# Selective-scan inner loop: dBu product moved to GpSimd in double-buffered SBUF, decay factors moved to a single PSUM tensor, with the waits and unit placement that go with it

A Trainium2 kernel in raw Bass, reviewed for correctness before it was run.

## The reference

~~~python
import numpy as np
import jax
import jax.numpy as jnp
def _softmax(x, axis=-1):
    return jax.nn.softmax(x, axis=axis)
def _gelu(x):
    return jax.nn.gelu(x, approximate=True)
def _silu(x):
    return jax.nn.silu(x)
def _sigmoid(x):
    return jax.nn.sigmoid(x)
def _layernorm(x, axis=-1, eps=1e-05):
    m = jnp.mean(x, axis=axis, keepdims=True)
    v = jnp.var(x, axis=axis, keepdims=True)
    return (x - m) / jnp.sqrt(v + eps)
def _scatter_add(tgt, idx, src, axis=0):
    return tgt.at[idx].add(src)
def _segment_sum(src, seg, n):
    return jax.ops.segment_sum(src, seg, n)
kernel_name = 'mk_prb_d2_jaxref_r8_ee508c'
def setup_inputs(seed: int=0):
    np.random.seed(seed)
    _w = jnp.asarray
    def _L0_attn_setup():
        import jax, jax.numpy as jnp
        import numpy as np
        from jax import lax
        H = 128
        EXPAND = 2
        I = EXPAND * H
        N = 16
        K = 4
        R = 64
        EPS = 1e-06
        B_SZ, L = (2, 128)
        def rmsnorm(x, w):
            v = jnp.mean(x.astype(jnp.float32) ** 2, axis=-1, keepdims=True)
            return w * (x * jax.lax.rsqrt(v + EPS)).astype(x.dtype)
        key = jax.random.key(seed)
        ks = jax.random.split(key, 10)
        s = 0.02
        inp = {'hidden_states': jax.random.normal(ks[0], (B_SZ, L, H), jnp.float32), 'in_proj_w': jax.random.normal(ks[1], (2 * I, H), jnp.float32) * s, 'conv_w': jax.random.normal(ks[2], (I, 1, K), jnp.float32) * s, 'conv_b': jnp.zeros((I,), jnp.float32), 'x_proj_w': jax.random.normal(ks[3], (R + 2 * N, I), jnp.float32) * s, 'dt_proj_w': jax.random.normal(ks[4], (I, R), jnp.float32) * s, 'dt_proj_b': jax.random.normal(ks[5], (I,), jnp.float32) * 0.1, 'dt_ln_w': jnp.ones((R,), jnp.float32), 'b_ln_w': jnp.ones((N,), jnp.float32), 'c_ln_w': jnp.ones((N,), jnp.float32), 'A_log': jnp.log(jnp.broadcast_to(jnp.arange(1, N + 1, dtype=jnp.float32)[None, :], (I, N))), 'D': jnp.ones((I,), jnp.float32), 'out_proj_w': jax.random.normal(ks[6], (H, I), jnp.float32) * s}
        return inp
    _L0_attn_in = _L0_attn_setup()
    def _L0_ffn_setup():
        import jax, jax.numpy as jnp
        import numpy as np
        D_MODEL = 128
        D_FF = 512
        NUM_EXPERTS = 8
        key = jax.random.key(seed)
        ks = jax.random.split(key, 8)
        scale_in = 1.0 / np.sqrt(D_MODEL)
        scale_ff = 1.0 / np.sqrt(D_FF)
        x = jax.random.normal(ks[0], (4, 256, D_MODEL), dtype=jnp.float32)
        gate_w = jax.random.uniform(ks[1], (NUM_EXPERTS, D_MODEL), jnp.float32, -scale_in, scale_in)
        gate_b = jax.random.uniform(ks[2], (NUM_EXPERTS,), jnp.float32, -scale_in, scale_in)
        expert_bias = jnp.zeros((NUM_EXPERTS,), dtype=jnp.float32)
        w1 = jax.random.uniform(ks[3], (NUM_EXPERTS, D_MODEL, D_FF), jnp.float32, -scale_in, scale_in)
        b1 = jax.random.uniform(ks[4], (NUM_EXPERTS, D_FF), jnp.float32, -scale_in, scale_in)
        w2 = jax.random.uniform(ks[5], (NUM_EXPERTS, D_FF, D_MODEL), jnp.float32, -scale_ff, scale_ff)
        b2 = jax.random.uniform(ks[6], (NUM_EXPERTS, D_MODEL), jnp.float32, -scale_ff, scale_ff)
        return {'x': x, 'gate_w': gate_w, 'gate_b': gate_b, 'expert_bias': expert_bias, 'w1': w1, 'b1': b1, 'w2': w2, 'b2': b2}
    _L0_ffn_in = _L0_ffn_setup()
    def _L1_attn_setup():
        import jax, jax.numpy as jnp
        import numpy as np
        import math
        EMBED_DIM = 128
        NUM_HEADS = 16
        HEAD_DIM = EMBED_DIM // NUM_HEADS
        WINDOW_SIZE = 64
        BATCH = 2
        SEQ_LEN = 256
        def _sliding_window_mask(seq_len: int, window_size: int) -> jnp.ndarray:
            i = jnp.arange(seq_len)[:, None]
            j = jnp.arange(seq_len)[None, :]
            allowed = jnp.abs(i - j) <= window_size // 2
            return jnp.where(allowed, 0.0, -jnp.inf).astype(jnp.float32)
        def _split_heads(t):
            b, s, d = t.shape
            return t.reshape(b, s, NUM_HEADS, HEAD_DIM).transpose(0, 2, 1, 3)
        key = jax.random.key(seed)
        ks = jax.random.split(key, 9)
        s = 1.0 / math.sqrt(EMBED_DIM)
        inp = {'x': jax.random.normal(ks[0], (BATCH, SEQ_LEN, EMBED_DIM), dtype=jnp.float32), 'Wq': jax.random.normal(ks[1], (EMBED_DIM, EMBED_DIM), dtype=jnp.float32) * s, 'bq': jnp.zeros((EMBED_DIM,), dtype=jnp.float32), 'Wk': jax.random.normal(ks[2], (EMBED_DIM, EMBED_DIM), dtype=jnp.float32) * s, 'bk': jnp.zeros((EMBED_DIM,), dtype=jnp.float32), 'Wv': jax.random.normal(ks[3], (EMBED_DIM, EMBED_DIM), dtype=jnp.float32) * s, 'bv': jnp.zeros((EMBED_DIM,), dtype=jnp.float32), 'Wo': jax.random.normal(ks[4], (EMBED_DIM, EMBED_DIM), dtype=jnp.float32) * s, 'bo': jnp.zeros((EMBED_DIM,), dtype=jnp.float32)}
        return inp
    _L1_attn_in = _L1_attn_setup()
    def _L1_ffn_setup():
        import jax, jax.numpy as jnp
        import numpy as np
        DIM = 128
        HIDDEN = 384
        SCALE = 1.0 / 127.0
        def _dequant(w_int, dtype):
            return w_int.astype(dtype) * jnp.asarray(SCALE, dtype)
        key = jax.random.key(seed)
        k_x, k_g, k_u, k_d = jax.random.split(key, 4)
        x = jax.random.normal(k_x, (4, 256, DIM), dtype=jnp.float32)
        w_gate = jax.random.randint(k_g, (HIDDEN, DIM), -127, 128, dtype=jnp.int32)
        w_up = jax.random.randint(k_u, (HIDDEN, DIM), -127, 128, dtype=jnp.int32)
        w_down = jax.random.randint(k_d, (DIM, HIDDEN), -127, 128, dtype=jnp.int32)
        return {'x': x, 'w_gate': w_gate, 'w_up': w_up, 'w_down': w_down}
    _L1_ffn_in = _L1_ffn_setup()
    _d = {'L0_attn_hidden_states': _L0_attn_in['hidden_states'], 'L0_attn_in_proj_w': _L0_attn_in['in_proj_w'], 'L0_attn_conv_w': _L0_attn_in['conv_w'], 'L0_attn_conv_b': _L0_attn_in['conv_b'], 'L0_attn_x_proj_w': _L0_attn_in['x_proj_w'], 'L0_attn_dt_proj_w': _L0_attn_in['dt_proj_w'], 'L0_attn_dt_proj_b': _L0_attn_in['dt_proj_b'], 'L0_attn_dt_ln_w': _L0_attn_in['dt_ln_w'], 'L0_attn_b_ln_w': _L0_attn_in['b_ln_w'], 'L0_attn_c_ln_w': _L0_attn_in['c_ln_w'], 'L0_attn_A_log': _L0_attn_in['A_log'], 'L0_attn_D': _L0_attn_in['D'], 'L0_attn_out_proj_w': _L0_attn_in['out_proj_w'], 'L0_ffn_gate_w': _L0_ffn_in['gate_w'], 'L0_ffn_gate_b': _L0_ffn_in['gate_b'], 'L0_ffn_expert_bias': _L0_ffn_in['expert_bias'], 'L0_ffn_w1': _L0_ffn_in['w1'], 'L0_ffn_b1': _L0_ffn_in['b1'], 'L0_ffn_w2': _L0_ffn_in['w2'], 'L0_ffn_b2': _L0_ffn_in['b2'], 'L1_attn_Wq': _L1_attn_in['Wq'], 'L1_attn_bq': _L1_attn_in['bq'], 'L1_attn_Wk': _L1_attn_in['Wk'], 'L1_attn_bk': _L1_attn_in['bk'], 'L1_attn_Wv': _L1_attn_in['Wv'], 'L1_attn_bv': _L1_attn_in['bv'], 'L1_attn_Wo': _L1_attn_in['Wo'], 'L1_attn_bo': _L1_attn_in['bo'], 'L1_ffn_w_gate': _L1_ffn_in['w_gate'], 'L1_ffn_w_up': _L1_ffn_in['w_up'], 'L1_ffn_w_down': _L1_ffn_in['w_down']}
    _x0 = _d['L0_attn_hidden_states']
    _d['L0_attn_hidden_states'] = jax.random.normal(jax.random.fold_in(jax.random.key(seed), 1), (8, 512, 128), dtype=_x0.dtype)
    del _x0
    return _d
def reference(L0_attn_hidden_states, L0_attn_in_proj_w, L0_attn_conv_w, L0_attn_conv_b, L0_attn_x_proj_w, L0_attn_dt_proj_w, L0_attn_dt_proj_b, L0_attn_dt_ln_w, L0_attn_b_ln_w, L0_attn_c_ln_w, L0_attn_A_log, L0_attn_D, L0_attn_out_proj_w, L0_ffn_gate_w, L0_ffn_gate_b, L0_ffn_expert_bias, L0_ffn_w1, L0_ffn_b1, L0_ffn_w2, L0_ffn_b2, L1_attn_Wq, L1_attn_bq, L1_attn_Wk, L1_attn_bk, L1_attn_Wv, L1_attn_bv, L1_attn_Wo, L1_attn_bo, L1_ffn_w_gate, L1_ffn_w_up, L1_ffn_w_down):
    def _L0_attn_ref(hidden_states, in_proj_w, conv_w, conv_b, x_proj_w, dt_proj_w, dt_proj_b, dt_ln_w, b_ln_w, c_ln_w, A_log, D, out_proj_w):
        import jax, jax.numpy as jnp
        import numpy as np
        from jax import lax
        H = 128
        EXPAND = 2
        I = EXPAND * H
        N = 16
        K = 4
        R = 64
        EPS = 1e-06
        B_SZ, L = (2, 128)
        def rmsnorm(x, w):
            v = jnp.mean(x.astype(jnp.float32) ** 2, axis=-1, keepdims=True)
            return w * (x * jax.lax.rsqrt(v + EPS)).astype(x.dtype)
        b, l, _ = hidden_states.shape
        proj = hidden_states @ in_proj_w.T
        hs, gate = (proj[..., :I], proj[..., I:])
        x = jnp.transpose(hs, (0, 2, 1))
        x = lax.conv_general_dilated(x, conv_w, (1,), [(1, 2)], feature_group_count=I, dimension_numbers=('NCH', 'OIH', 'NCH'))
        x = x + conv_b[None, :, None]
        u = jax.nn.silu(jnp.transpose(x, (0, 2, 1)))
        x_dbl = u @ x_proj_w.T
        dt = rmsnorm(x_dbl[..., :R], dt_ln_w)
        Bm = rmsnorm(x_dbl[..., R:R + N], b_ln_w)
        Cm = rmsnorm(x_dbl[..., R + N:], c_ln_w)
        dt = jax.nn.softplus(dt @ dt_proj_w.T + dt_proj_b)
        A = -jnp.exp(A_log)
        dA = jnp.exp(dt[..., None] * A)
        dBu = (dt * u)[..., None] * Bm[:, :, None, :]
        def step(h, inp):
            dA_t, dBu_t = inp
            h = dA_t * h + dBu_t
            return (h, h)
        h0 = jnp.zeros((b, I, N), jnp.float32)
        _, h_seq = lax.scan(step, h0, (jnp.transpose(dA, (1, 0, 2, 3)), jnp.transpose(dBu, (1, 0, 2, 3))))
        y = jnp.einsum('lbin,bln->bli', h_seq, Cm)
        y = y + u * D
        y = y * jax.nn.silu(gate)
        return y @ out_proj_w.T
    def _L0_ffn_ref(x, gate_w, gate_b, expert_bias, w1, b1, w2, b2):
        import jax, jax.numpy as jnp
        import numpy as np
        D_MODEL = 128
        D_FF = 512
        NUM_EXPERTS = 8
        gate_logits = jnp.einsum('bsd,ed->bse', x, gate_w) + gate_b + expert_bias
        top_idx = jnp.argmax(gate_logits, axis=-1)
        out = jnp.zeros_like(x)
        for e in range(NUM_EXPERTS):
            mask = (top_idx == e)[..., None].astype(x.dtype)
            h = jax.nn.relu(jnp.einsum('bsd,df->bsf', x, w1[e]) + b1[e])
            y = jnp.einsum('bsf,fd->bsd', h, w2[e]) + b2[e]
            out = out + mask * y
        return out
    def _L1_attn_ref(x, Wq, bq, Wk, bk, Wv, bv, Wo, bo):
        import jax, jax.numpy as jnp
        import numpy as np
        import math
        EMBED_DIM = 128
        NUM_HEADS = 16
        HEAD_DIM = EMBED_DIM // NUM_HEADS
        WINDOW_SIZE = 64
        BATCH = 2
        SEQ_LEN = 256
        def _sliding_window_mask(seq_len: int, window_size: int) -> jnp.ndarray:
            i = jnp.arange(seq_len)[:, None]
            j = jnp.arange(seq_len)[None, :]
            allowed = jnp.abs(i - j) <= window_size // 2
            return jnp.where(allowed, 0.0, -jnp.inf).astype(jnp.float32)
        def _split_heads(t):
            b, s, d = t.shape
            return t.reshape(b, s, NUM_HEADS, HEAD_DIM).transpose(0, 2, 1, 3)
        b, s, d = x.shape
        q = _split_heads(x @ Wq + bq)
        k = _split_heads(x @ Wk + bk)
        v = _split_heads(x @ Wv + bv)
        scores = jnp.einsum('bhqd,bhkd->bhqk', q, k) / math.sqrt(HEAD_DIM)
        scores = scores + _sliding_window_mask(s, WINDOW_SIZE)
        probs = jax.nn.softmax(scores, axis=-1)
        attn = jnp.einsum('bhqk,bhkd->bhqd', probs, v)
        attn = attn.transpose(0, 2, 1, 3).reshape(b, s, d)
        return attn @ Wo + bo
    def _L1_ffn_ref(x, w_gate, w_up, w_down):
        import jax, jax.numpy as jnp
        import numpy as np
        DIM = 128
        HIDDEN = 384
        SCALE = 1.0 / 127.0
        def _dequant(w_int, dtype):
            return w_int.astype(dtype) * jnp.asarray(SCALE, dtype)
        wg = _dequant(w_gate, x.dtype)
        wu = _dequant(w_up, x.dtype)
        wd = _dequant(w_down, x.dtype)
        gate = jnp.einsum('bsd,hd->bsh', x, wg)
        up = jnp.einsum('bsd,hd->bsh', x, wu)
        h = jax.nn.silu(gate) * up
        return jnp.einsum('bsh,dh->bsd', h, wd)
    x = L0_attn_hidden_states
    xn = _layernorm(x, axis=-1)
    x = x + _L0_attn_ref(xn, L0_attn_in_proj_w, L0_attn_conv_w, L0_attn_conv_b, L0_attn_x_proj_w, L0_attn_dt_proj_w, L0_attn_dt_proj_b, L0_attn_dt_ln_w, L0_attn_b_ln_w, L0_attn_c_ln_w, L0_attn_A_log, L0_attn_D, L0_attn_out_proj_w) + _L0_ffn_ref(xn, L0_ffn_gate_w, L0_ffn_gate_b, L0_ffn_expert_bias, L0_ffn_w1, L0_ffn_b1, L0_ffn_w2, L0_ffn_b2)
    xn = _layernorm(x, axis=-1)
    x = x + _L1_attn_ref(xn, L1_attn_Wq, L1_attn_bq, L1_attn_Wk, L1_attn_bk, L1_attn_Wv, L1_attn_bv, L1_attn_Wo, L1_attn_bo) + _L1_ffn_ref(xn, L1_ffn_w_gate, L1_ffn_w_up, L1_ffn_w_down)
    return x
_drawn_inputs = setup_inputs
def setup_inputs(seed=0):
    import zlib
    import numpy as np
    out = dict(_drawn_inputs(seed))
    spreads = {'L0_attn_conv_b': (0.0, 0.543),
     'L0_attn_dt_ln_w': (1.0, 0.6),
     'L0_attn_b_ln_w': (1.0, 0.6),
     'L0_attn_c_ln_w': (1.0, 0.6),
     'L0_attn_D': (1.0, 0.6),
     'L0_ffn_expert_bias': (0.0, 0.1),
     'L1_attn_bq': (0.0, 0.8),
     'L1_attn_bk': (0.0, 2.0),
     'L1_attn_bv': (0.0, 2.0),
     'L1_attn_bo': (0.0, 2.0)}
    factors = {'L0_attn_in_proj_w': 3.955,
     'L0_attn_conv_w': 8.0,
     'L0_attn_x_proj_w': 7.174,
     'L0_attn_dt_proj_w': 8.0,
     'L0_attn_dt_proj_b': 8.0,
     'L0_attn_A_log': 8.0,
     'L0_attn_out_proj_w': 3.776,
     'L1_attn_Wq': 8.0,
     'L1_attn_Wk': 8.0,
     'L1_attn_Wv': 8.0,
     'L1_attn_Wo': 8.0,
     'L0_ffn_b1': 3.54,
     'L0_ffn_b2': 2.875}
    for name, (base, spread) in spreads.items():
        noise = np.random.default_rng([zlib.crc32(name.encode()), seed]).standard_normal(out[name].shape)
        drawn = base * np.exp(spread * noise) if base else spread * noise
        out[name] = jnp.asarray(drawn.astype(out[name].dtype))
    for name, factor in factors.items():
        out[name] = (out[name] * factor).astype(out[name].dtype)
    return out
~~~

## The kernel before

This version passed the check below.

Parts that the change does not touch are left out, as marked.

~~~python
from contextlib import ExitStack
import numpy as np
import concourse.bass as bass
from concourse import mybir
F32 = mybir.dt.float32
BF16 = mybir.dt.bfloat16
I32 = mybir.dt.int32
U32 = mybir.dt.uint32
ALU = mybir.AluOpType
ACT = mybir.ActivationFunctionType
AX_X = mybir.AxisListType.X
P = 128
B, L, H = 8, 512, 128
NT = L // P
I, N, R, KC = 256, 16, 64, 4
NH = I // P
E, FF = 8, 512
FC = FF // P
HEADS, HD = 16, 8
WIN = 32
GQ = 32
G = L // GQ
KW = GQ + 2 * WIN
RG = 4
HID = 384
HC = HID // P
LN_EPS = 1e-5
RMS_EPS = 1e-6
NEG = -1e30
XW = R + 2 * N
TT = B * NT
MG = 4
NM = -(-(TT + E - 1) // MG) * MG
PACK = {}
# ... lines 35 to 43 left out
PACK_W = _at
ROUTE_SLOTS, ROUTE_TILES = 22, 25
RING = 4
MOE_BANKS = 3
WX_RING = 5
WX_B1, WX_W2, WX_B2 = FF, FF + FC, FF + FC + FC * H
WX = WX_B2 + H
CONSTS, FFN_CONSTS = 18, 20
MOE_AT = 4
SLOTS = 28
ATTN_AT = 10
FFN_AT = {12: 0, 16: 1, 20: 2}
PRE_AT = {0: ["xnT"], 1: ["hs0"], 2: ["hs1"], 3: ["conv0", "zg0"], 4: ["conv1", "sg0"], 5: ["conv2", "zg1"],
          6: ["conv3", "sg1"], 8: ["u"], 9: ["xdbl"], 10: ["ss"], 12: ["xdr"], 13: ["bc"], 15: ["dtT"],
          18: ["dtp0"], 19: ["drl0", "dtp1"], 21: ["drl1"], 22: ["de"], 23: ["dw"], 24: ["dln"], 25: ["dt"],
          26: ["dtu"], 27: ["start"]}
LAYER1_AT = {2: ["out"], 3: ["outT0", "outT1", "x1c"], 4: ["ln_a"], 5: ["ln_b"], 6: ["q", "k"], 7: ["v0", "v1"],
             8: ["v2", "v3"]}
FINISH_AT = {0: ["attnT"], 1: ["fin"], 2: ["finT0", "finT1"]}
def plan():
    slots = []
    for slot in range(SLOTS):
# ... lines 66 to 75 left out
        if n is not None:
            units.append(("scan", "step", n))
        if 3 <= g <= G + 1 and g % 2:
            units.append(("attn", "averages", g - 2))
# ... lines 80 to 94 left out
        if n is not None:
            units.append(("scan", "spread", n))
        slots.append(units)
    return slots
PLAN_AT = plan()
PLAN = [unit for units in PLAN_AT for unit in units]
LEAD = [("stats", 0), ("stats", 1), ("norm", 0), ("stats", 2), ("norm", 1)]
# ... lines 102 to 131 left out
EARLY_AT = early()
# ... lines 133 to 153 left out
def program(nc, hidden, pack, wx_d, ffn_d, xn_d, xs_d, ys_d, bc_d, out):
    ctx = ExitStack()
    with ctx:
        def sb(name, shape, dt=F32):
            return ctx.enter_context(nc.sbuf_tensor(name, shape, dt))
        def bank(name):
            return ctx.enter_context(nc.psum_tensor(name, [P, 512], F32))
        def sem(name):
            return ctx.enter_context(nc.semaphore(name))
# ... lines 163 to 191 left out
        ss = sb("ss", [P, NT, 3])
        ms = sb("ms", [P, NT, 3])
        rr = sb("rr", [P, NT, 3])
        xdr = sb("xdr", [P, NT, XW])
        xdn = sb("xdn", [P, NT, XW])
        dtT = sb("dtT", [XW, L])
        bcr = [sb(f"bcr{k}", [P, 2, L]) for k in range(RING)]
        dc = sb("dc", [P, NH, L])
        z = [sb(f"z{k}", [P, NH, L]) for k in range(2)]
        th = sb("th", [P, NH, L])
        tg = sb("tg", [P, NH, L])
        dt = [sb(f"dt{k}", [P, NH, L])[:] for k in range(2)]
        dtu = [sb(f"dtu{k}", [P, NH, L])[:] for k in range(2)]
        sg = [sb(f"sg{k}", [P, NH, L])[:] for k in range(2)]
        drl_all = sb("drl", [P, NH, L])
        drl = drl_all[:]
        dab, de, dw, dln = z[0][:], z[1][:], th[:], tg[:]
        yg = dtu
        dA = [sb(f"dA{k}", [P, NH, L]) for k in range(2)]
        rbuf = sb("rbuf", [P, NH, L])
        hst = [sb(f"hst{k}", [P, NH, L]) for k in range(2)]
        hc = [sb(f"hc{k}", [P, NH, L]) for k in range(2)]
        logits = rbuf[:, 0, 0:TT * E].rearrange("p (t e) -> p t e", e=E)
        leq = rbuf[:, 0, TT * E:2 * TT * E].rearrange("p (t e) -> p t e", e=E)
        lcand = rbuf[:, 1, 0:TT * E].rearrange("p (t e) -> p t e", e=E)
        lmax = sb("lmax", [P, TT])
        onehot = sb("onehot", [P, TT, E], BF16)
        ones_t = sb("ones_t", [P, TT * E])
        cnt = sb("cnt", [P, E])
        cnt_i = sb("cnt_i", [P, E], I32)
        padded = sb("padded", [P, E])
        pad_end = sb("pad_end", [P, E])
        off = sb("off", [P, E])
        slot_f = sb("slot_f", [P, TT])
        slot_u = sb("slot_u", [P, TT], U32)
        slot_b = sb("slot_b", [P, NT], U32)
        tile_f = sb("tile_f", [P, NM])
# ... lines 229 to 257 left out
        k_flat = kT[:].rearrange("p r t -> p (r t)")
        v_flat = vw_all[:].rearrange("p g r d -> p (g r d)")
        xna = [(k_flat if k < 4 else v_flat)[:, k % 4 * L:(k % 4 + 1) * L].rearrange("p (j d) -> p j d", d=H)
               for k in range(B)]
        by_expert = [t[:].rearrange("p j d -> p (j d)")[:, k * TT * E:(k + 1) * TT * E]
                     .rearrange("p (e t) -> p e t", e=E) for t in (x1r, xn1) for k in range(2)]
        tot, upto, slot_e = by_expert[0:3]
        tile_cmp = qT[:, 0:NM * E].rearrange("p (t e) -> p t e", e=E)
        q_flat = qbd[:].rearrange("p g h q -> p (g h q)")
        a_flat = attn_all[:].rearrange("p g r h d -> p (g r h d)")
        p_flat = pT_all[:].rearrange("p k q -> p (k q)")
        wx = [t[:, 0:WX] for t in (q_flat, a_flat, p_flat, k_flat, v_flat)]
        xg = [t[:, 3 * L:4 * L].rearrange("p (j d) -> p j d", d=H) for t in (q_flat, a_flat)]
        xgT = [p_flat[:, 3 * L + k * P:3 * L + (k + 1) * P] for k in range(MOE_BANKS)]
        h_T = [fh[:, k, :] for k in range(MOE_BANKS)]
        ys = [y_out[:], fsg[:].rearrange("p (j d) -> p j d", d=H)]
        work = [bank("work0"), bank("work1")]
        work1 = bank("work1_l1")
        dBu = ctx.enter_context(nc.psum_tensor("dBu", [P, NH, L], F32))
        y_bank = [bank("y_bank0"), bank("y_bank1")]
        more = bank("more")
        bank0 = work[0]
        bank1 = [work[1], work1, more]
        gates2d = more[:, 0:TT * E]
        gates_bank = gates2d.rearrange("p (t e) -> p t e", e=E)
        rank2d, tot_bank = y_bank[0][:, 0:TT * E], y_bank[1][:, 0:TT * E]
        rank_bank = rank2d
        moe_bank = bank1
        s_pack, s_ffn = sem("pack_in"), sem("ffn_in")
        s_const = sem("const_ready")
        s_constp = sem("constp_ready")
        s_expa = sem("expa_ready")
        s_xin, s_xres, s_out = sem("x_in_landed"), sem("x_res_landed"), sem("out_stored")
        s_full0 = sem("work_full")
        s_free0 = sem("bank0_free")
        s_full1 = sem("work_l1_full")
        s_free1 = [sem(f"bank1_{k}_free") for k in range(3)]
# ... lines 295 to 325 left out
        s_dt = sem("dt_ready")
        s_dtu = sem("dtu_ready")
        s_bcd = sem("bc_rows_stored")
        s_bcr = [sem(f"bc_ring{k}_in") for k in range(RING)]
        s_dA, s_dBu, s_h, s_hc = sem("dA_ready"), sem("dBu_ready"), sem("h_ready"), sem("hc_ready")
        s_ys = sem("y_summed")
        s_yg = sem("yg_ready")
# ... lines 333 to 335 left out
        s_nmax, s_rden, s_attn, s_fth = sem("nmax_ready"), sem("rden_ready"), sem("attn_ready"), sem("ffn_tanh_ready")
        block = ctx.enter_context(nc.Block())
        def seq(dram, b):
            if isinstance(b, int):
# ... lines 340 to 394 left out
        def _(sp):
# ... lines 396 to 441 left out
            def bc_rows(b, n):
                before(sp, s_hc, b * N + n - RING + 1)
                rows = bc_d[b:b + 1].rearrange("o (k n) t -> o n k t", k=2)
                sp.dma_start(bcr[n % RING][:], rows[:, n, :, :].to_broadcast([P, 2, L])).then_inc(s_bcr[n % RING], 16)
            def body(it, par):
                for name, k, b in units(it):
                    early(name, k)
# ... lines 449 to 451 left out
                    if name == "start":
                        sp.wait_ge(s_bcd, b * 16 + 16)
                        for n in range(RING - 1):
                            bc_rows(b, n)
                    if name == "spread" and k + RING - 1 < N:
                        bc_rows(b, k + RING - 1)
                    if name == "xnT" and (not isinstance(b, int) or b + 1 < B):
                        full0(sp, b, "xnT")
# ... lines 460 to 465 left out
                    if name == "rows":
                        before(sp, s_x1c, b)
                        sp.dma_start(x_res[:], seq(hidden, b)).then_inc(s_xres, 16)
            for name, k in LEAD:
                early(name, k)
            for it in range(-1, B + 2):
                body(it, it % 2)
            sp.wait_ge(s_out, 16 * B)
        @block.vector
        def _(dve):
            v = nc.vector
            v.memset(minus_half[:], -0.5).then_inc(s_const, 1)
            v.memset(one[:], 1.0).then_inc(s_const, 1)
            v.memset(hs[:], 0.0).then_inc(s_const, 1)
            v.memset(xn1T[:], 0.0).then_inc(s_const, 1)
            v.memset(onesb[:], 1.0).then_inc(s_const, 1)
            v.memset(ones_t[:], 1.0).then_inc(s_const, 1)
            for k in range(2):
                v.memset(dA[k][:], 0.0).then_inc(s_const, 1)
            dve.wait_ge(s_const, 1)
            def stats_of(k):
                dve.wait_ge(s_xa[k % 4], k // 4 * 16 + 16)
                s = k % 2 * NT
                for j in range(NT):
                    v.bn_stats(stats[:, s + j, :], xa[k % 4][:, j, :]).then_inc(s_astat, 1)
                dve.wait_ge(s_astat, k * 9 + 4)
                before(dve, s_arstd, k - 1)
                v.memset(tick[:], 0.0)
                for j in range(NT):
                    v.bn_aggr(mv[:, s + j, :], stats[:, s + j, :]).then_inc(s_astat, 1)
                dve.wait_ge(s_astat, k * 9 + 8)
                v.tensor_scalar(var_e[:, s:s + NT], mv[:, s:s + NT, 1], LN_EPS, None, ALU.add).then_inc(s_astat, 1)
            def norm_of(k):
                dve.wait_ge(s_arstd, k + 1)
                s = k % 2 * NT
                for j in range(NT):
                    v.tensor_scalar(xna[k][:, j, :], xa[k % 4][:, j, :], mv[:, s + j, 0:1], rstd[:, s + j:s + j + 1],
# ... lines 503 to 506 left out
            a = PACK["conv_w"][0]
            v.tensor_scalar(half_c[:], pk[:, a:a + NH * (KC + 1)], 0.5, None, ALU.mult).then_inc(s_const, 1)
            a = PACK["in_proj"][0]
            v.tensor_scalar(pk[:, a + I:a + 2 * I], pk[:, a + I:a + 2 * I], 0.5, None, ALU.mult).then_inc(s_const, 1)
            v.tensor_copy(identb[:], pc("ident")).then_inc(s_const, 1)
            v.tensor_copy(bandb[:], pc("band").rearrange("p (v k) -> p v k", v=3).unsqueeze(2)
                          .to_broadcast([P, 3, RG, KW])).then_inc(s_const, 1)
            v.tensor_copy(belowb[:], pc("below")).then_inc(s_const, 1)
            for h in range(NH):
                v.tensor_scalar(diag_d[:, h, :], pc("ident"), pc("d")[:, h:h + 1], None, ALU.mult).then_inc(s_const, 1)
            v.tensor_tensor(gate_row[:], pc("gate_b"), pc("expert_b"), ALU.add).then_inc(s_const, 1)
            v.tensor_scalar(bq_s[:], pc("bq"), float(HD) ** -0.5, None, ALU.mult).then_inc(s_const, 1)
            dve.wait_ge(s_expa, 1)
            v.tensor_scalar(neg_a[:], exp_a[:].rearrange("p (h n) -> p h n", h=NH), -1.0, None, ALU.mult).then_inc(s_const, 1)
            dve.wait_ge(s_ffn, 16)
            v.tensor_scalar(ffn[:], ffn_i, 1.0 / 127.0, None, ALU.mult).then_inc(s_const, 1)
            dve.wait_ge(s_const, FFN_CONSTS - 1)
            v.tensor_scalar(ffn[:, 0, :], ffn[:, 0, :], 0.5, None, ALU.mult).then_inc(s_const, 1)
            dve.wait_ge(s_const, FFN_CONSTS)
            route_no = [0]
            def routed(ins):
# ... lines 528 to 530 left out
            def pick():
                dve.wait_ge(s_agate, B)
                dve.wait_ge(s_zero, 16)
                routed(v.tensor_tensor(logits, gates_bank, gate_row[:].unsqueeze(1).to_broadcast([P, TT, E]), ALU.add))
                routed(v.tensor_reduce(lmax[:], logits, AX_X, ALU.max))
                routed(v.tensor_tensor(leq, logits, lmax[:].unsqueeze(2).to_broadcast([P, TT, E]), ALU.is_equal))
                routed(v.scalar_tensor_tensor(lcand, leq, -100.0, pc("expert_no").unsqueeze(1).to_broadcast([P, TT, E]),
                                              ALU.mult, ALU.add))
                routed(v.tensor_reduce(lmax[:], lcand, AX_X, ALU.min))
                routed(v.tensor_tensor(onehot[:], lcand, lmax[:].unsqueeze(2).to_broadcast([P, TT, E]), ALU.is_equal))
            def place():
                dve.wait_ge(s_count, 1)
# ... lines 543 to 554 left out
                routed(v.tensor_tensor(slot_e, upto, rank_bank.rearrange("p (t e) -> p e t", e=E), ALU.add))
                routed(v.tensor_tensor(slot_e, slot_e, off[:].unsqueeze(2).to_broadcast([P, E, TT]), ALU.add))
                routed(v.tensor_tensor(slot_e, slot_e, onehot[:].rearrange("p t e -> p e t"), ALU.mult))
                routed(v.tensor_reduce(slot_f[:], slot_e.rearrange("p e t -> p t e"), AX_X, ALU.add))
                routed(v.tensor_copy(slot_u[:], slot_f[:]))
                slots_at = route_no[0]
                routed(v.tensor_tensor(tile_cmp, pad_end[:].unsqueeze(1).to_broadcast([P, NM, E]),
                                       pc("tile_at").unsqueeze(2).to_broadcast([P, NM, E]), ALU.is_le))
                routed(v.tensor_reduce(tile_f[:], tile_cmp, AX_X, ALU.add))
                routed(v.tensor_scalar(tile_e[:], tile_f[:], float(E - 1), None, ALU.min))
# ... lines 565 to 567 left out
                    stats_of(k)
                elif name == "norm":
                    norm_of(k)
                elif name == "pick":
                    pick()
                elif name == "place":
                    place()
                elif name == "add":
                    r, j = divmod(k, MG)
                    dve.wait_ge(s_mdn, k + 1)
                    if j == 0 and r >= 2:
                        dve.wait_ge(s_yst[r % 2], 16 * (r // 2))
                    v.tensor_tensor(ys[r % 2][:, j, :], moe_bank[k % MOE_BANKS][:, 0:H],
                                    wx[k % WX_RING][:, WX_B2:WX], ALU.add).then_inc(s_myc, 1)
                elif name == "clear":
                    v.memset(kT[:], 0.0).then_inc(s_clear, 1)
                    v.memset(vw, 1.0).then_inc(s_clear, 1)
            def step(n, b, par):
                if n == 0:
                    dve.wait_ge(s_dtu, b + 1)
                dve.wait_ge(s_bcr[n % RING], (b * (N // RING) + n // RING) * 16 + 16)
                before(dve, s_h, b * N + n)
                v.tensor_tensor(dBu[:], dtu[par], bcr[n % RING][:, 0:1, :].to_broadcast([P, NH, L]),
                                ALU.mult).then_inc(s_dBu, 1)
                dve.wait_ge(s_dBu, b * N + n + 1)
                dve.wait_ge(s_dA, (b * N + n + 1) * NH)
                before(dve, s_hc, b * N + n - 1)
                v.tensor_tensor_scan(hst[n % 2][:].rearrange("p h t -> p (h t)"),
                                     dA[n % 2][:].rearrange("p h t -> p (h t)"),
                                     dBu[:].rearrange("p h t -> p (h t)"), 0.0,
                                     ALU.mult, ALU.add).then_inc(s_h, 1)
            def conv(k, b):
                for h in range(NH):
                    src = hs[:, h, k:k + L]
                    w = half_c[:, h * KC + k:h * KC + k + 1]
                    if k == 0:
                        done0(dve, b, f"hs{h}")
                        before(dve, s_de, b)
                        v.tensor_scalar(z[0][:, h, :], src, w, half_c[:, NH * KC + h:NH * KC + h + 1],
                                        ALU.mult, ALU.add).then_inc(s_conv, 1)
                    else:
                        dve.wait_ge(s_conv, b * NH * KC + (k - 1) * NH + h + 1)
                        v.scalar_tensor_tensor(z[k % 2][:, h, :], src, w, z[(k - 1) % 2][:, h, :],
                                               ALU.mult, ALU.add).then_inc(s_conv, 1)
            def pre(name, b, par):
                if name.startswith("conv"):
                    conv(int(name[4:]), b)
                elif name in ("sg0", "sg1"):
                    h = int(name[2:])
                    dve.wait_ge(s_tg, b * NH + h + 1)
                    before(dve, s_yg, (b - 1) * NH)
                    v.scalar_tensor_tensor(sg[par][:, h, :], tg[:, h, :], 1.0, bank0[:],
                                           ALU.add, ALU.mult).then_inc(s_free0, 1)
                elif name == "u":
# ... lines 622 to 626 left out
                elif name == "ss":
# ... lines 628 to 630 left out
                    dve.wait_ge(s_ss, b * 5 + 3)
                    v.tensor_tensor(ms[:], ss[:], pc("rms_n").unsqueeze(1).to_broadcast([P, NT, 3]),
                                    ALU.mult).then_inc(s_ss, 1)
                    dve.wait_ge(s_ss, b * 5 + 4)
                    v.tensor_scalar(ms[:], ms[:], RMS_EPS, None, ALU.add).then_inc(s_ss, 1)
                elif name == "xdr":
# ... lines 637 to 639 left out
                    for k, (a, w) in enumerate(((0, R), (R, N), (R + N, N))):
                        last = v.tensor_tensor(xdr[:, :, a:a + w], xd[:, :, a:a + w],
                                               rr[:, :, k:k + 1].to_broadcast([P, NT, w]), ALU.mult)
                        last.then_inc(s_free0 if k == 2 else s_xdr, 1)
                elif name in ("drl0", "drl1"):
# ... lines 645 to 648 left out
                elif name == "dw":
# ... lines 650 to 652 left out
                    v.scalar_tensor_tensor(dc[:], dw, -1.0, de, ALU.add, ALU.subtract).then_inc(s_dc, 1)
                elif name == "dt":
                    dve.wait_ge(s_dc, b * 2 + 1)
                    dve.wait_ge(s_dln, b + 1)
                    v.tensor_tensor(dc[:], dln, dc[:], ALU.subtract).then_inc(s_dc, 1)
                    dve.wait_ge(s_dc, b * 2 + 2)
                    done0(dve, b, "dtp1")
                    v.tensor_tensor(dt[par], dc[:], drl, ALU.add).then_inc(s_dt, 1)
                elif name == "dtu":
                    dve.wait_ge(s_dt, b + 1)
                    dve.wait_ge(s_u, b * NH + NH)
                    if not isinstance(b, int) or b >= 2:
                        full1(dve, b - 2, "out")
                    v.tensor_tensor(dtu[par], dt[par], u[:], ALU.mult).then_inc(s_dtu, 1)
            def layer1(name, k, b, par):
                if name == "y_end":
                    dve.wait_ge(s_ys, b * (N + 1) + N + 1)
                    for h in range(NH):
                        v.tensor_tensor(dtu[par][:, h, :], y_bank[h][:], sg[par][:, h, :], ALU.mult).then_inc(s_yg, 1)
                elif name in ("outT0", "outT1"):
                    c = int(name[4:])
# ... lines 674 to 699 left out
                elif name == "averages":
# ... lines 701 to 709 left out
                    for j in range(4):
                        q = slice(32 * j, 32 * j + 32)
                        last = v.tensor_tensor(attn[:, k - 1:k + 1, :, j, :], o[q, :, :, HD * j:HD * j + HD],
                                               rden[q, :, :].unsqueeze(3).to_broadcast([32, 2, RG, HD]), ALU.mult)
                        last.then_inc(free1(key) if j == 3 else s_attn, 1)
                elif name == "ffn":
# ... lines 716 to 721 left out
                elif name in ("finT0", "finT1"):
                    c = int(name[4:])
                    full1(dve, b, name)
                    v.tensor_tensor(y_out[:, 2 * c:2 * c + 2, :], x1r[:, 2 * c:2 * c + 2, :],
                                    w1k(name)[:, 0:2 * P].rearrange("p (j d) -> p j d", j=2),
                                    ALU.add).then_inc(free1(name), 1)
            def body(it, par):
                for name, k, b in units(it):
                    if isinstance(it, int):
                        early(name, k)
                    if name == "step":
                        step(k, b, par)
                    elif name == "rows":
                        before(dve, s_moe, b * 16 * NT)
                        v.tensor_tensor(slot_b[:], slot_f[:, 4 * b:4 * b + 4] if isinstance(b, int) else
                                        slot_f[:, bass.ds(b * 4, 4)],
                                        one[:].to_broadcast([P, NT]), ALU.mult).then_inc(s_slot, 1)
                    else:
                        pre(name, b, 1 - par)
                        layer1(name, k, b, 1 - par)
            iterations(dve, body)
        @block.scalar
        def _(act):
            s = nc.scalar
            act.wait_ge(s_pack, 16)
            s.activation(exp_a[:], pc("a_log"), ACT.Exp).then_inc(s_expa, 1)
            act.wait_ge(s_const, CONSTS)
            def early(name, k):
                if name == "xT":
                    act.wait_ge(s_axT, k + 1)
                    before(act, s_agate, k - 1)
                    s.activation(xaT[k % 2], bank1[k % 2][:], ACT.Copy).then_inc(s_axTc, 1)
                elif name == "xt":
                    act.wait_ge(s_xgT, k + 1)
                    before(act, s_mh, k - MOE_BANKS + 1)
                    s.activation(xgT[k % MOE_BANKS], moe_bank[k % MOE_BANKS][:, 0:P], ACT.Copy).then_inc(s_xgTc, 1)
                elif name == "up":
                    act.wait_ge(s_mh, k + 1)
                    act.wait_ge(s_const, FFN_CONSTS)
                    before(act, s_mdn, k - MOE_BANKS + 1)
                    for c in range(FC):
                        q = slice(c * P, (c + 1) * P)
                        last = s.activation(h_T[k % MOE_BANKS][:, q], moe_bank[k % MOE_BANKS][:, q], ACT.Relu,
                                            bias=wx[k % WX_RING][:, WX_B1 + c:WX_B1 + c + 1])
                    last.then_inc(s_mr, 1)
            def decays(n, b, par):
                if n == 0:
                    act.wait_ge(s_dt, b + 1)
                before(act, s_h, b * N + n - 1)
                for h in range(NH):
                    s.activation(dA[n % 2][:, h, 1:L], dt[par][:, h, 1:L], ACT.Exp,
                                 scale=neg_a[:, h, n:n + 1]).then_inc(s_dA, 1)
            def pre(name, b, par):
                if name == "xnT":
                    full0(act, b, name)
                    s.copy(xnT[:], bank0[:]).then_inc(s_free0, 1)
                elif name in ("hs0", "hs1"):
                    h = int(name[2:])
                    full0(act, b, name)
                    before(act, s_conv, b * NH * KC)
                    s.copy(hs[:, h, 1:1 + L], bank0[:]).then_inc(s_free0, 1)
                elif name in ("zg0", "zg1"):
                    h = int(name[2:])
                    full0(act, b, name)
                    before(act, s_dc, 2 * b)
                    s.activation(tg[:, h, :], bank0[:], ACT.Tanh).then_inc(s_tg, 1)
                elif name == "conv3":
                    for h in range(NH):
                        act.wait_ge(s_conv, b * NH * KC + (KC - 1) * NH + h + 1)
# ... lines 791 to 804 left out
                elif name == "de":
                    act.wait_ge(s_dab, b * NH + NH)
                    act.wait_ge(s_u, b * NH + NH)
                    s.activation(de, dab, ACT.Exp, scale=-1.0).then_inc(s_de, 1)
                elif name == "dln":
                    act.wait_ge(s_dw, b + 1)
                    s.activation(dln, dw, ACT.Ln).then_inc(s_dln, 1)
                elif name == "start":
                    decays(0, b, par)
            def layer1(name, k, b):
                if name == "out":
# ... lines 816 to 842 left out
                elif name == "exp":
# ... lines 844 to 846 left out
                    for r in range(RG):
                        last = s.activation(pexp[k % 2][:, r, :], w1k(f"s{k}")[:, r * KW:(r + 1) * KW], ACT.Exp,
                                            bias=nmax[:, k, r:r + 1])
                    last.then_inc(free1(f"s{k}"), 1)
                elif name == "turn":
                    full1(act, b, f"pT{k}")
                    s.copy(pT[k % 4][:], w1k(f"pT{k}")[0:KW, :]).then_inc(free1(f"pT{k}"), 1)
                elif name == "ffn":
                    full1(act, b, f"gate{k}")
                    s.activation(fth[:], w1k(f"gate{k}")[:], ACT.Tanh).then_inc(s_fth, 1)
                elif name == "attnT":
                    full1(act, b, name)
                    s.activation(attnT[:], w1k(name)[:], ACT.Identity, bias=pc("bv")).then_inc(free1(name), 1)
                elif name == "fin":
                    full1(act, b, name)
                    s.activation(finT[:], w1k(name)[:], ACT.Identity, bias=pc("bo")).then_inc(free1(name), 1)
            def body(it, par):
                for name, k, b in units(it):
                    if isinstance(it, int):
                        early(name, k)
                    if name == "step":
                        if k + 1 < N:
                            decays(k + 1, b, par)
                    else:
                        pre(name, b, 1 - par)
                        layer1(name, k, b)
            iterations(act, body)
        @block.gpsimd
        def _(pool):
            g_ = nc.gpsimd
            g_.memset(rbuf[:], 0.0).then_inc(s_constp, 1)
            def zero_slots():
                pool.wait_ge(s_constp, 1)
                pool.dma_start(xs_d.rearrange("i j p d -> (i j p d)").rearrange("(q r n) -> q r n", q=P, n=L),
                               rbuf[:, 0:1, :].to_broadcast([P, NM * H // L, L])).then_inc(s_zero, 16)
            pool.wait_ge(s_const, 1)
            def early(name, k):
                if name == "stats":
                    if k == 3:
                        zero_slots()
                    s = k % 2 * NT
                    pool.wait_ge(s_astat, k * 9 + 9)
                    before(pool, s_axn, (k - 1) * NT)
                    g_.tensor_tensor(rstd[:, s:s + NT], var_e[:, s:s + NT], minus_half[:, 0:NT],
                                     ALU.pow).then_inc(s_arstd, 1)
                elif name == "scatter":
                    pool.wait_ge(s_route, ROUTE_SLOTS)
                    for t in range(TT):
                        g_.indirect_dma_start(xs_d.rearrange("i j p d -> (i j p) d"),
                                              bass.IndirectOffsetOnAxis(ap=slot_u[:, t:t + 1], axis=0),
                                              xna[t // NT][:, t % NT, :], None).then_inc(s_scat, 16)
            for name, k in LEAD:
                early(name, k)
            pool.wait_ge(s_const, CONSTS)
            def rows(b):
                if isinstance(b, int) and b == 0:
                    for k in range(2):
                        pool.wait_ge(s_yst[k], 16 * NM // MG // 2)
                pool.wait_ge(s_xres, b * 16 + 16)
                pool.wait_ge(s_slot, b + 1)
                g_.tensor_tensor(tick_p[:], one[:], one[:], ALU.mult)
                for j in range(NT):
                    g_.indirect_dma_start(x_res[:, j, :], None, ys_d.rearrange("i j p d -> (i j p) d"),
                                          bass.IndirectOffsetOnAxis(ap=slot_b[:, j:j + 1], axis=0),
                                          compute_op=ALU.add).then_inc(s_moe, 16)
            def bc(b):
                done0(pool, b, "xdbl")
                if not isinstance(b, int) or b >= 1:
                    full0(pool, b - 1, "dtT")
                g_.tensor_tensor(xdn[:], xdr[:], pc("ln_row").unsqueeze(1).to_broadcast([P, NT, XW]),
                                 ALU.mult).then_inc(s_bc3, 1)
            def times_c(b, n):
                pool.wait_ge(s_h, b * N + n + 1)
                pool.wait_ge(s_bcr[n % RING], (b * (N // RING) + n // RING) * 16 + 16)
                before(pool, s_ys, b * (N + 1) + n)
                g_.tensor_tensor(hc[n % 2][:], hst[n % 2][:], bcr[n % RING][:, 1:2, :].to_broadcast([P, NH, L]),
                                 ALU.mult).then_inc(s_hc, 1)
            def body(it, par):
                for name, k, b in units(it):
                    if isinstance(it, int):
                        early(name, k)
                    if name == "step":
                        times_c(b, k)
                    elif name == "rows":
                        rows(b)
                    elif name == "ss":
                        pool.wait_ge(s_ss, b * 5 + 5)
                        g_.tensor_tensor(rr[:].rearrange("p j k -> p (j k)"), ms[:].rearrange("p j k -> p (j k)"),
                                         minus_half[:, 0:NT * 3], ALU.pow).then_inc(s_rr, 1)
                    elif name == "bc":
                        bc(b)
                    elif name == "ln_a":
                        pool.wait_ge(s_stat1, b * 9 + 9)
                        g_.tensor_tensor(rstd1[:], var1[:], minus_half[:, 0:NT], ALU.pow).then_inc(s_rstd1, 1)
                    elif name == "q":
                        done1(pool, b, "q")
                        g_.tensor_tensor(qbd[:], qT[:].rearrange("p (g q) -> p g q", q=GQ).unsqueeze(2)
                                         .to_broadcast([P, G, RG, GQ]),
                                         pc("heads").unsqueeze(1).unsqueeze(3).to_broadcast([P, G, RG, GQ]),
                                         ALU.mult).then_inc(s_qbd, 1)
            iterations(pool, body)
        @block.tensor
        def _(pe):
            t = nc.tensor
            ident = pc("ident")
            pe.wait_ge(s_pack, 16)
            pe.wait_ge(s_const, CONSTS)
            def early(name, k):
                if name == "xT":
# ... lines 956 to 993 left out
            def sum_y(b, n):
# ... lines 995 to 1004 left out
                last.then_inc(s_ys, 1)
            def pre(name, b, par):
                if name == "xnT":
                    take0(pe, b, name)
# ... lines 1009 to 1031 left out
                elif name in ("dtp0", "dtp1"):
                    h = int(name[3:])
                    take0(pe, b, name)
                    t.matmul(bank0[:], pc("dt_proj", R)[:, h * P:(h + 1) * P], dtT[0:R, :], start=True,
                             stop=True).then_inc(s_full0, 1)
            def layer1(name, k, b, par):
                if name == "y_end":
                    sum_y(b, N - 1)
                elif name == "out":
# ... lines 1041 to 1044 left out
                    for h in range(NH):
                        last = t.matmul(w1k(name)[:], pc("out_proj")[:, h * P:(h + 1) * P], dtu[par][:, h, :],
                                        start=(h == 0), stop=(h == NH - 1))
                    last.then_inc(s_full1, 1)
# ... lines 1049 to 1111 left out
                elif name == "fin":
# ... lines 1113 to 1116 left out
                    t.matmul(w1k(name)[:], pc("wo"), attnT[:], start=False, stop=True).then_inc(s_full1, 1)
            def body(it, par):
                for name, k, b in units(it):
                    if isinstance(it, int):
# ... lines 1121 to 1124 left out
                    else:
                        pre(name, b, 1 - par)
                        layer1(name, k, b, 1 - par)
            iterations(pe, body)
def kernel(**inputs):
# ... lines 1130 to 1135 left out
    def rows(m):
        return np.concatenate([m, np.zeros((P - m.shape[0], m.shape[1]), m.dtype)], axis=0)
    def spread(m):
        return np.broadcast_to(m.reshape(1, -1), (P, m.size))
    q, k = np.arange(P)[:, None] % GQ, np.arange(KW)[None, :]
# ... lines 1141 to 1143 left out
    parts = {
# ... lines 1145 to 1151 left out
        "bv": a["L1_attn_bv"].reshape(H, 1), "bo": a["L1_attn_bo"].reshape(H, 1),
        "ln_row": spread(ln_row),
        "gate_b": spread(a["L0_ffn_gate_b"]), "expert_b": spread(a["L0_ffn_expert_bias"]),
        "ident": np.eye(P, dtype=f),
# ... lines 1156 to 1171 left out
    args = [nc.dram_tensor(n, m.shape, mybir.dt.from_np(m.dtype), kind="ExternalInput").ap() for n, m in arrays.items()]
    out = nc.dram_tensor("out", (B, L, H), F32, kind="ExternalOutput").ap()
    xn_d = nc.dram_tensor("xn_d", (B, L, H), F32, kind="Internal").ap()
    xs_d = nc.dram_tensor("xs_d", (NM // MG, MG, P, H), F32, kind="Internal").ap()
    ys_d = nc.dram_tensor("ys_d", (NM // MG, MG, P, H), F32, kind="Internal").ap()
    bc_d = nc.dram_tensor("bc_d", (B, 2 * N, L), F32, kind="Internal").ap()
# ... lines 1178 to 1181 left out
~~~

## The change

The change takes the per-state product `dtu * B` off the Vector engine, which then issues only the scan in each step. GpSimd computes it one step ahead in `times_b`, into two SBUF buffers `dBu[0..1]`, because that engine cannot reach PSUM. The two PSUM banks that held `dBu` now hold a single `dA`, which ScalarE fills with the exponentials. ScalarE issues the next step's decays at the `spread` unit, after the current scan, because there is only one `dA` buffer.

~~~diff
--- before.py
+++ after.py
@@ -206,9 +206,9 @@
         drl_all = sb("drl", [P, NH, L])
         drl = drl_all[:]
         dab, de, dw, dln = z[0][:], z[1][:], th[:], tg[:]
         yg = dtu
-        dA = [sb(f"dA{k}", [P, NH, L]) for k in range(2)]
+        dBu = [sb(f"dBu{k}", [P, NH, L]) for k in range(2)]
         rbuf = sb("rbuf", [P, NH, L])
         hst = [sb(f"hst{k}", [P, NH, L]) for k in range(2)]
         hc = [sb(f"hc{k}", [P, NH, L]) for k in range(2)]
         logits = rbuf[:, 0, 0:TT * E].rearrange("p (t e) -> p t e", e=E)
@@ -272,9 +272,9 @@
         h_T = [fh[:, k, :] for k in range(MOE_BANKS)]
         ys = [y_out[:], fsg[:].rearrange("p (j d) -> p j d", d=H)]
         work = [bank("work0"), bank("work1")]
         work1 = bank("work1_l1")
-        dBu = ctx.enter_context(nc.psum_tensor("dBu", [P, NH, L], F32))
+        dA = ctx.enter_context(nc.psum_tensor("dA", [P, NH, L], F32))
         y_bank = [bank("y_bank0"), bank("y_bank1")]
         more = bank("more")
         bank0 = work[0]
         bank1 = [work[1], work1, more]
@@ -480,9 +480,9 @@
             v.memset(xn1T[:], 0.0).then_inc(s_const, 1)
             v.memset(onesb[:], 1.0).then_inc(s_const, 1)
             v.memset(ones_t[:], 1.0).then_inc(s_const, 1)
             for k in range(2):
-                v.memset(dA[k][:], 0.0).then_inc(s_const, 1)
+                v.memset(dA[:, k, :], 0.0).then_inc(s_const, 1)
             dve.wait_ge(s_const, 1)
             def stats_of(k):
                 dve.wait_ge(s_xa[k % 4], k // 4 * 16 + 16)
                 s = k % 2 * NT
@@ -582,20 +582,14 @@
                 elif name == "clear":
                     v.memset(kT[:], 0.0).then_inc(s_clear, 1)
                     v.memset(vw, 1.0).then_inc(s_clear, 1)
             def step(n, b, par):
-                if n == 0:
-                    dve.wait_ge(s_dtu, b + 1)
-                dve.wait_ge(s_bcr[n % RING], (b * (N // RING) + n // RING) * 16 + 16)
-                before(dve, s_h, b * N + n)
-                v.tensor_tensor(dBu[:], dtu[par], bcr[n % RING][:, 0:1, :].to_broadcast([P, NH, L]),
-                                ALU.mult).then_inc(s_dBu, 1)
                 dve.wait_ge(s_dBu, b * N + n + 1)
                 dve.wait_ge(s_dA, (b * N + n + 1) * NH)
                 before(dve, s_hc, b * N + n - 1)
                 v.tensor_tensor_scan(hst[n % 2][:].rearrange("p h t -> p (h t)"),
-                                     dA[n % 2][:].rearrange("p h t -> p (h t)"),
-                                     dBu[:].rearrange("p h t -> p (h t)"), 0.0,
+                                     dA[:].rearrange("p h t -> p (h t)"),
+                                     dBu[n % 2][:].rearrange("p h t -> p (h t)"), 0.0,
                                      ALU.mult, ALU.add).then_inc(s_h, 1)
             def conv(k, b):
                 for h in range(NH):
                     src = hs[:, h, k:k + L]
@@ -766,11 +760,11 @@
                     last.then_inc(s_mr, 1)
             def decays(n, b, par):
                 if n == 0:
                     act.wait_ge(s_dt, b + 1)
-                before(act, s_h, b * N + n - 1)
+                before(act, s_h, b * N + n)
                 for h in range(NH):
-                    s.activation(dA[n % 2][:, h, 1:L], dt[par][:, h, 1:L], ACT.Exp,
+                    s.activation(dA[:, h, 1:L], dt[par][:, h, 1:L], ACT.Exp,
                                  scale=neg_a[:, h, n:n + 1]).then_inc(s_dA, 1)
             def pre(name, b, par):
                 if name == "xnT":
                     full0(act, b, name)
@@ -863,9 +857,9 @@
             def body(it, par):
                 for name, k, b in units(it):
                     if isinstance(it, int):
                         early(name, k)
-                    if name == "step":
+                    if name == "spread":
                         if k + 1 < N:
                             decays(k + 1, b, par)
                     else:
                         pre(name, b, 1 - par)
@@ -914,8 +908,15 @@
                 if not isinstance(b, int) or b >= 1:
                     full0(pool, b - 1, "dtT")
                 g_.tensor_tensor(xdn[:], xdr[:], pc("ln_row").unsqueeze(1).to_broadcast([P, NT, XW]),
                                  ALU.mult).then_inc(s_bc3, 1)
+            def times_b(b, n, par):
+                if n == 0:
+                    pool.wait_ge(s_dtu, b + 1)
+                pool.wait_ge(s_bcr[n % RING], (b * (N // RING) + n // RING) * 16 + 16)
+                before(pool, s_h, b * N + n - 1)
+                g_.tensor_tensor(dBu[n % 2][:], dtu[par], bcr[n % RING][:, 0:1, :].to_broadcast([P, NH, L]),
+                                 ALU.mult).then_inc(s_dBu, 1)
             def times_c(b, n):
                 pool.wait_ge(s_h, b * N + n + 1)
                 pool.wait_ge(s_bcr[n % RING], (b * (N // RING) + n // RING) * 16 + 16)
                 before(pool, s_ys, b * (N + 1) + n)
@@ -925,9 +926,13 @@
                 for name, k, b in units(it):
                     if isinstance(it, int):
                         early(name, k)
                     if name == "step":
+                        if k + 1 < N:
+                            times_b(b, k + 1, par)
                         times_c(b, k)
+                    elif name == "start":
+                        times_b(b, 0, 1 - par)
                     elif name == "rows":
                         rows(b)
                     elif name == "ss":
                         pool.wait_ge(s_ss, b * 5 + 5)
~~~

## The check

The check is the build for the chip, then a run in the instruction-level simulator with its race detector on. The run must end, and the outputs must be finite and agree with the reference within bounds. The ways it can end:

A. it passes
B. a data race: two accesses to the same memory (SBUF, PSUM or DRAM) that nothing orders, a PSUM bank conflict among them
C. a semaphore race: a wait that different increments can meet, or an increment or clear that is not ordered with a wait and can change what the wait sees
D. deadlock or hang: instructions wait on each other for ever, whether the build finds the cycle, the simulator stops, or the run times out
E. NaN or inf turns up in an output or on the way
F. wrong values: finite, but they differ from the reference by more than the check allows
G. a read of memory that was never written or still holds another tile's data, or an access out of bounds
H. the build refuses the kernel: no space, an operand or instruction that the hardware rules do not allow, or a check of the builder such as low-precision accumulation
I. the chip stops the program with an error

## The review, before the run

**dA, now one PSUM tensor of two banks.** ScalarE writes it in `decays` and the scan reads it.
- Read after write: `dve.wait_ge(s_dA, (b * N + n + 1) * NH)`. Each `decays` adds NH = 2, so the target is exactly step n's second half.
- Write after read: `before(act, s_h, b * N + n)`. After scan n-1 of batch b, `s_h` is b*16+n. For n = 0 it is b*16, which is scan 15 of the previous batch.
- The old bound was one lower and would have been wrong for a single buffer; it was changed.
- These two waits also exclude a ScalarE/VectorE bank collision.

**Column 0 of dA.** `v.memset(dA[:, k, :], 0.0)` covers both halves, and `decays` writes only `1:L`. The zero that resets the state at each half therefore persists. ScalarE first waits for `CONSTS`. The Vector increments up to `neg_a` are 6 + 2 + 10 = 18, so the memsets are covered.

**dBu, two SBUF buffers.** GpSimd writes and the scan reads.
- Read after write: `dve.wait_ge(s_dBu, b * N + n + 1)`, with one increment per `times_b`. The order is 0 at `start`, then k+1 at step k while `k + 1 < N`, which makes 16 per batch.
- Write after read: `before(pool, s_h, b * N + n - 1)`, so scan n-2 is finished. For n = 0 of batch b the bound is b*16-1, scan 14 of the previous batch, the last reader of `dBu[0]`.

**dtu, now read by GpSimd.** The first read waits on `s_dtu >= b + 1`. VectorE later overwrites the buffer in `y_end`, and again two batches on. VectorE has by then waited for `s_dBu` = b*16+16 before scan 15, so all sixteen GpSimd reads are complete. Parity agrees: `start` passes `1 - par`, as `pre` does for `dtu`, and steps pass `par`. For it = -1, par is 1, so batch 0 uses buffer 0 in both places.

**bcr ring.** Both readers are now on GpSimd. `bc_rows` waits on `s_hc` for `times_c(n-4)`. That instruction waited on scan n-4, which waited on `times_b(n-4)`, so the B half is also free. The count `(b * 4 + n // 4) * 16 + 16` is right for row n. Row k+1, needed at step k, is issued at `start` or at `spread` k-2, and needs only `times_c(k-3)`.

**hst and the removed waits.** `before(dve, s_hc, b * N + n - 1)` still guards the `hst` reuse. Dropping VectorE's own `s_h` wait is harmless: `s_dA` for step n already implies scan n-1 through ScalarE.

**Deadlock.** Scan k needs `times_b(k)` from step k-1 and `decays(k)` from `spread` k-1, both earlier in the plan. GpSimd at step k first needs scan k-1, then scan k. ScalarE at `spread` k needs scan k, issued earlier in the same slot.

The tightest place is `start` in slot 27, where ScalarE now waits for scan 15 instead of scan 14. If step 15 sits in slot 27 after `start`, scan 15 still needs only `decays(15)` from `spread` 14 and `times_b(15)` from step 14. A cycle would need VectorE to wait, before step 15, on ScalarE work placed after `start`. Part of `plan()` is not shown, so this spot deserves the least trust.

**Hardware rules.** GpSimd touches only SBUF (`dtu`, `bcr`, `dBu`). The scan has one PSUM input, as before, with the roles swapped. The PSUM total stays at eight banks, and the two-bank tensor keeps its place in the allocation order. SBUF use is unchanged, two [P, 2, 512] fp32 buffers for two. PSUM writes are fp32. The Trainium skill's PSUM page allows VectorE at most one PSUM tensor input, and this meets it.

**Numerics.** It is the same fp32 product on another engine, and the same exponentials. No new uninitialised bytes are read.

**Unit dispatch.** On ScalarE, `step` now falls through to `pre` and `layer1`, and no visible branch matches that name. `start` on GpSimd is new and distinct from the other names in its chain. A use of `dA` or `dBu` in the omitted lines is unlikely, since `dA` had to keep its zero column and both changed type.

Chances: A 88, B 3, C 1, D 3, E 1, F 1, G 1, H 2, I 0.
Forecast: A

## The result

The version failed with a data race.

~~~text
RaceCondition: Single-core race (core 0)
WRITE(kT) without proper synchronization with prior op READ(kT) which is DVE instruction #266, but this WRITE is only synchronized with DVE instructions through #264.
Prior Instruction I-1540 : DVE TensorTensor wait:S[expert_y_full]>=39 out=[dt.float32@fsg_set+256:[[512, 128], [1, 128]]] in=[dt.float32@more_set:[[512, 128], [1, 128]], dt.float32@kT_set+1028:[[2304, 128], [1, 128]]] op=AluOpType.add  update:S[expert_y_ready]++1
Current Instruction I-1550 : DVE Memset out=[dt.float32@kT_set:[[2304, 128], [1, 2304]]] mode=Const constant=0  update:S[kv_cleared]++1
Prior Instruction Traceback:
  File 
~~~

## The repair

A later version passed the same check. Against the failing version:

~~~diff
--- before.py
+++ after.py
@@ -574,18 +574,19 @@
                     place()
                 elif name == "add":
                     r, j = divmod(k, MG)
                     dve.wait_ge(s_mdn, k + 1)
                     if j == 0 and r >= 2:
                         dve.wait_ge(s_yst[r % 2], 16 * (r // 2))
                     v.tensor_tensor(ys[r % 2][:, j, :], moe_bank[k % MOE_BANKS][:, 0:H],
                                     wx[k % WX_RING][:, WX_B2:WX], ALU.add).then_inc(s_myc, 1)
                 elif name == "clear":
+                    dve.wait_ge(s_myc, NM)
                     v.memset(kT[:], 0.0).then_inc(s_clear, 1)
                     v.memset(vw, 1.0).then_inc(s_clear, 1)
             def step(n, b, par):
                 dve.wait_ge(s_dBu, b * N + n + 1)
                 dve.wait_ge(s_dA, (b * N + n + 1) * NH)
                 before(dve, s_hc, b * N + n - 1)
                 v.tensor_tensor_scan(hst[n % 2][:].rearrange("p h t -> p (h t)"),
                                      dA[:].rearrange("p h t -> p (h t)"),
                                      dBu[n % 2][:].rearrange("p h t -> p (h t)"), 0.0,
~~~

## Why

The two instructions are one `add` and `clear`, both on VectorE. Neither is touched by the change.

**Which add it is.** The tool's prior instruction waits for `expert_y_full>=39`. In `add` that wait is `dve.wait_ge(s_mdn, k + 1)`, so k = 38. The operands agree:
- 38 % 3 = 2 selects `more` as the PSUM bank.
- divmod(38, 4) = (9, 2) selects `ys[1]`, which is `fsg`, at column 2 * 128 = 256.
- 38 % 5 = 3 selects `wx[3]`, a slice of `k_flat`, which is `kT`.
- `WX_B2` = 512 + 4 + 512 = 1028, the offset shown on `kT_set`.

So tile 38's bias row lies in `kT`, and `v.memset(kT[:], 0.0)` in `clear` overwrites it. `clear` has no wait of its own. The detector does not count issue order between these two VectorE instructions as ordering. It knew VectorE complete only through #264, and the read is #266.

**What ordered them before.** The old `step` issued the product on VectorE with `.then_inc(s_dBu, 1)` and then ran `dve.wait_ge(s_dBu, b * N + n + 1)`. VectorE was waiting for its own newest instruction. The message counts coverage "through #264", so such a wait covers every earlier VectorE instruction, including adds issued since the previous scan.

The change leaves that wait's text as it was but moves the increment to GpSimd's `times_b`. GpSimd's wait on `s_h` for step n is `b * N + n - 1`, which reaches back only to scan n-2. The `s_dA` wait reaches scan n-1 through ScalarE's `before(act, s_h, b * N + n)`. Neither of these `s_h` bounds covers VectorE work issued between scan n-1 and scan n. The deleted `before(dve, s_h, b * N + n)` reached only scan n-1 as well, so the self-wait on the product is the cover that was lost.

**The repair.** Its single line is `dve.wait_ge(s_myc, NM)` before the memsets. TT = 32 and E = 8, so NM is 39 rounded up to a multiple of 4, which is 40. Each add increments `s_myc` once when it completes, so 40 means all forty adds have finished reading. That is a real ordering, tied to the data at risk, and not a way of silencing the check.

It also covers add 39, which reads `wx[4]` in `v_flat`, a view of `vw_all`; the second memset writes `vw`, whose definition is left out but which by its name lies in the same tensor. The printed message does not name that pair.

The repair cannot block itself. Since the repaired version ended, add 39 must stand before `clear` in VectorE's order; otherwise VectorE would wait there for its own later increment.

The repaired version keeps the swap of `dA` and `dBu` between PSUM and SBUF, the new `decays` bound, the move to `spread` and `times_b`. None of them needed correction.

**Not settled.** The lines that place `clear` and the adds among the steps are left out, and so is `before`. Which instruction #264 is, and which step's self-wait stood between add 38 and `clear`, cannot be read off. That a step stood there is inferred: the earlier version passed with the same `add` and `clear`, and what the other waits taken from VectorE (`s_dtu`, `s_bcr`, `s_h`) proved is still reached through `s_dBu` and `s_dA`.

## On a chip

Harm is unlikely but not shown. The Trainium skill's VectorE page measures stale data for a same-engine read after a write with no semaphore, while this is a write after a read, which it does not measure. VectorE's queue is strict FIFO and a memset takes one cycle per element, so if it fills `kT` in ascending order it reaches column 1028 about a thousand cycles after it starts, whereas the add reads only 128 elements; that argument is not run.

## The review in hindsight

The step that went wrong is the check of the removed waits. It discusses one of them: "Dropping VectorE's own `s_h` wait is harmless: `s_dA` for step n already implies scan n-1 through ScalarE." That sentence is right, since scan n-1 is still reached. The check does not mention the other loss: the old wait on the product was VectorE's wait for its own newest instruction, and it ordered more than the scan's own buffers.

The review checked `s_dBu` as a count, "with one increment per `times_b`", and as cover for the `dtu` reads. It did not ask what VectorE lost when the increment moved off its own queue. Before, the wait proved everything VectorE had issued so far; afterwards it proves GpSimd work and what that engine had waited for: through its `s_h` wait, VectorE up to scan n-2, and for n = 0, through its `s_dtu` wait, VectorE up to the `dtu` product.

The printed code was enough to raise the suspicion. `clear` overwrites `kT` and `vw` with no wait at all. `wx` includes `k_flat` and `v_flat`, and `add` reads `wx[k % WX_RING][:, WX_B2:WX]`. With NM = 40, the last two adds use `wx[3]`, which is in `kT`, and `wx[4]`, which is in `vw_all` and so, by the name, shares memory with `vw`. Their order therefore had to rest on some wait elsewhere on VectorE, and the change removes the self-wait that VectorE made in every step.

The review gave least trust to a deadlock at `start`, which was not the fault, and gave B only 3. Its checks of `dA`, `dBu`, `dtu` and the ring agree with the repaired version, which keeps those parts and passes.

## What to carry to other kernels

When an instruction moves to another engine, its semaphore increment moves with it, and a wait whose text is unchanged may stop being an engine's wait on its own progress. List every pair on the old engine that reuses memory without a wait of its own, including code outside the edited loop and buffers reached through aliases, and find what still orders each pair. A wait on a counter tied to the data itself, such as all readers done before a clear, does not depend on what a neighbouring loop happens to wait for.
